# A change to a kernel

A Trainium2 kernel in Tile for eight cores. Each change is traced through the code before it is run; then its result is given, and at the end why.

## The inputs

From the reference program:

~~~python
kernel_name = 'mk_decoder_postln_d1_seqx_r4_85ff9e'
~~~

The reference program's inputs, by name, type and shape, before any split over the cores:

~~~text
x: bfloat16 [32, 128, 256]
ctx_1024: bfloat16 [32, 128, 256]
L0_attn_W_in: bfloat16 [1024, 256]
L0_attn_W_conv: bfloat16 [512, 1, 4]
L0_attn_b_conv: bfloat16 [512]
L0_attn_W_x: bfloat16 [32, 512]
L0_attn_W_dt: bfloat16 [512, 512]
L0_attn_b_dt: bfloat16 [512]
L0_attn_W_out: bfloat16 [256, 512]
L0_attn_A_log: bfloat16 [512, 16]
L0_attn_D: bfloat16 [512]
L0_xattn_w_q: bfloat16 [256, 256]
L0_xattn_b_q: bfloat16 [256]
L0_xattn_w_k: bfloat16 [256, 256]
L0_xattn_b_k: bfloat16 [256]
L0_xattn_w_v: bfloat16 [256, 256]
L0_xattn_b_v: bfloat16 [256]
L0_xattn_w_o: bfloat16 [256, 256]
L0_xattn_b_o: bfloat16 [256]
L0_ffn_w1: bfloat16 [1024, 256]
L0_ffn_b1: bfloat16 [1024]
L0_ffn_w2: bfloat16 [256, 1024]
L0_ffn_b2: bfloat16 [256]
~~~

## The kernel

This version passes the check below.

~~~python
import concourse.bass as bass
import concourse.tile as tile
from concourse import mybir
from concourse.replica_groups import PhysicalAddress, get_dma_mask_from_physical, logical_to_physical_core_id
BF = mybir.dt.bfloat16
FP16 = mybir.dt.float16
F32 = mybir.dt.float32
I32 = mybir.dt.int32
I8 = mybir.dt.int8
U8 = mybir.dt.uint8
AF = mybir.ActivationFunctionType
ALU = mybir.AluOpType
AX = mybir.AxisListType
ET = mybir.EngineType
GROUPS = [list(range(8))]
ATT_ORDER = '''
Yeh:2 A1a:0 A1a:1 A1b:0 A1c:0 V:0 A1d:0 Ypm:2 A1b:1 A1e:0 Ve:0 A1c:1 A1d:1 Yg:2 A1e:1 A1f:0
A1a:2 A1f:1 A2a:0 A1b:2 A1a:3 A2b:0 A1c:2 A1d:2 A2c:0 A1b:3 A1e:2 Bm:0:0 A1c:3 A2d:0 A1d:3 A1f:2
Bm:0:1 A1e:3 A2e:0 A2a:2 A2a:1 A1f:3 A2b:2 B:0:0 A2b:1 A2a:3 Br:0:0 A2c:1 B:0:1 A2d:1 Bm:1:0 A2e:1
A2c:2 Br:0:1 B:1:0 A2d:2 Br:1:0 A2b:3 C1a:0 Bm:1:1 B:1:1 A2e:2 Bm:2:0 Br:1:1 A2c:3 B:2:0 A2d:3 C1b:0
Bm:2:1 Br:2:0 B:2:1 C1a:1 V:2 Br:2:1 Cm:0:0 C2:0:0 Ve:2 V:3 E:0:0 C1b:1 Cm:0:1 C2:0:1 A2e:3 Bm:3:1
S:0:0 E:0:1 B:3:1 Ve:3 Bm:3:0 S:0:1 Br:3:1 B:3:0 C1a:2 Br:3:0 Cm:1:0 C2:1:0 D1a:0 E:1:0 C1b:2 Cm:1:1
C2:1:1 D1b:0 C1a:3 D1c:0 S:1:0 E:1:1 Cm:2:0 V:1 C1b:3 D2a:0 C2:2:0 Ve:1 Cm:2:1 S:1:1 C2:2:1 D2b:0
E:2:0 D2c:0 D1a:1 E:2:1 S:2:0 Cm:3:1 D1b:1 D1c:1 C2:3:1 D2d:0 S:2:1 D2a:1 Cm:3:0 E:3:1 D2e:0 D2h:0
D2f:0 C2:3:0 D2g:0 D2b:1 D1a:2 E:3:0 D2n:0 D1b:2 D1c:2 D2j:0 D2i:0 D1a:3 D2a:2 D2c:1 D1b:3 D2b:2
D1c:3 D2c:2 D2d:1 D2a:3 D2e:1 D2f:1 D2d:2 D2b:3 D2g:1 D2e:2 D2c:3 D2h:2 D2f:2 D2h:1 D2g:2 D2d:3
D2n:1 D2e:3 D2n:2 D2f:3 D2j:1 D2i:1 D2g:3 D2h:3 D2j:2 D2i:2 D2i:3 D2n:3 D2j:3
'''
def input_shard_spec():
    b = ("core_a", "core_b", "hbm")
    return {"x": (b, None, None), "ctx_1024": (b, None, None),
            "L0_ffn_w1": (b, None), "L0_ffn_w2": (b, None), "L0_ffn_b2": (b,)}
def kernel(tc, ins, outs):
    nc = tc.nc
    out = outs[0]
    pe, dve, act, pool, sp = nc.tensor, nc.vector, nc.scalar, nc.gpsimd, nc.sync
    with (
        tc.sbuf_pool(name="c", bufs=1) as C,
        tc.sbuf_pool(name="w", bufs=2) as W,
    ):
        manual = tc.manual_schedule(engines={ET.PE, ET.Activation, ET.DVE, ET.Pool})
        manual.__enter__()
        start_pool = tc.psum_pool(name="ps", bufs=8)
        PS = start_pool.__enter__()
        def misc0(shape, dt=F32):
            return PS.tile(shape, dt, name="s")
        xT = C.tile([128, 2, 2, 256], BF, name="xT")
        winT = C.tile([128, 2, 1024], BF, name="winT")
        wdtT = C.tile([128, 4, 512], BF, name="wdtT")
        wxT = C.tile([128, 4, 16], BF, name="wxT")
        woutT = C.tile([128, 4, 256], BF, name="woutT")
        ctxT = C.tile([128, 2, 512], BF, name="ctxT")
        x_sb = C.tile([128, 4, 256], BF, name="x_sb")
        wconv = C.tile([128, 4, 4], BF, name="wconv")
        alog = C.tile([128, 4, 16], BF, name="alog")
        vec0 = C.tile([4, 128], BF, name="vec0")
        vec = C.tile([16, 128], BF, name="vec")
        wq = C.tile([128, 2, 256], BF, name="wq")
        wk = C.tile([128, 2, 256], BF, name="wk")
        wv = C.tile([128, 2, 256], BF, name="wv")
        wo = C.tile([128, 2, 256], BF, name="wo")
        rows = C.tile([1, 4, 256], BF, name="rows")
        w1 = C.tile([128, 256], BF, name="w1")
        w2 = C.tile([32, 1024], BF, name="w2")
        b2bc = C.tile([128, 32], BF, name="b2bc")
        W_in = ins["L0_attn_W_in"]
        for u in range(2):
            act.dma_start(x_sb[u * 64:(u + 1) * 64], ins["x"][:, :, :].rearrange("b (k u) c -> u k b c", u=2)[u])
        act.dma_start(wconv[:], ins["L0_attn_W_conv"][:, :, :].rearrange("(o p) u k -> p o (u k)", p=128))
        act.dma_start(vec0[:], ins["L0_attn_b_conv"][:].rearrange("(o p) -> o p", p=128))
        act.dma_start(alog[:], ins["L0_attn_A_log"][:, :].rearrange("(o p) n -> p o n", p=128))
        for h in range(2):
            sp.dma_start_transpose(winT[:, :, h * 512:(h + 1) * 512], W_in[h * 512:(h + 1) * 512, :])
        sp.dma_start_transpose(wdtT[:, :, 0:256], ins["L0_attn_W_dt"][0:256, :])
        sp.dma_start_transpose(wdtT[:, :, 256:512], ins["L0_attn_W_dt"][256:512, :])
        sp.dma_start_transpose(wxT[:], ins["L0_attn_W_x"][16:32, :])
        for i, (n, k) in enumerate((("L0_attn_b_dt", 4), ("L0_attn_D", 4), ("L0_ffn_b1", 8))):
            sp.dma_start(vec[4 * i:4 * i + k, :], ins[n][:].rearrange("(o p) -> o p", p=128))
        sp.dma_start(w1[:], ins["L0_ffn_w1"][:, :])
        sp.dma_start(w2[:], ins["L0_ffn_w2"][:, :])
        sp.dma_start(b2bc[:], ins["L0_ffn_b2"][:].rearrange("(u c) -> u c", u=1).to_broadcast((128, 32)))
        sp.dma_start_transpose(ctxT[:], ins["ctx_1024"][:, :, :].rearrange("b t c -> (b t) c"))
        sp.dma_start_transpose(woutT[:], ins["L0_attn_W_out"][:, :])
        for t, n in ((wk, "w_k"), (wv, "w_v"), (wq, "w_q"), (wo, "w_o")):
            sp.dma_start(t[:], ins["L0_xattn_" + n][:, :].rearrange("(o p) c -> p o c", p=128))
        for i, n in enumerate(("b_q", "b_k", "b_v", "b_o")):
            sp.dma_start(rows[0:1, i, :], ins["L0_xattn_" + n][:].rearrange("(u c) -> u c", u=1))
        idf = C.tile([128, 128], F32, name="idf")
        idb = C.tile([128, 128], BF, name="idb")
        idk = C.tile([128, 64], BF, name="idk")
        onesf = C.tile([128, 128], F32, name="onesf")
        onesb = C.tile([1, 512], BF, name="onesb")
        zero = C.tile([128, 512], BF, name="zero")
        maskq = C.tile([128, 4, 128], BF, name="maskq")
        maskk = C.tile([128, 4, 128], BF, name="maskk")
        xpad = C.tile([128, 3, 2, 4, 66], BF, name="xpad")
        xnat = C.tile([128, 4, 132], BF, name="xnat")
        hhs = [C.tile([128, 1025], BF, name=f"hh{i}") for i in range(3)]
        dve.memset(zero[:], 0.0)
        pool.memset(onesf[:], 1.0)
        pool.affine_select(idb[:], onesf[:], pattern=[[1, 128]], compare_op=ALU.is_equal, fill=0.0, base=0, channel_multiplier=-1)
        pool.memset(xpad[:, :, :, :, 0:2], 0.0)
        pool.memset(xnat[:, :, 0:4], 0.0)
        for u in range(2):
            s = slice(u * 64, (u + 1) * 64)
            pool.tensor_copy(idk[s], idb[s, s])
        pool.affine_select(idf[:], onesf[:], pattern=[[1, 128]], compare_op=ALU.is_equal, fill=0.0, base=0, channel_multiplier=-1)
        for t in hhs:
            pool.memset(t[:, 0:1], 0.0)
        pool.memset(onesb[:], 1.0)
        neghalf = C.tile([128, 1], F32, name="neghalf")
        pool.memset(neghalf[:], -0.5)
        c1024 = C.tile([128, 1], F32, name="c1024")
        pool.memset(c1024[:], 1024.0)
        eps = C.tile([128, 1], F32, name="eps")
        pool.memset(eps[:], 1.0e-5)
        euler = C.tile([128, 16], F32, name="euler")
        pool.memset(euler[:], 2.718281828459045)
        tbl = C.tile([128, 1], F32, name="tbl")
        act.activation(tbl[:], zero[:, 0:1], AF.Silu)
        pw = misc0([128, 512])
        def warm(n):
            for _ in range(n):
                pe.matmul(pw[:], zero[:, 0:128], zero[:], start=True, stop=True)
        warm(7)
        xps = misc0([128, 2, 4, 128], BF)
        for c in range(2):
            for b in range(4):
                pe.transpose(xps[:, c, b, :], x_sb[:, b, c * 128:(c + 1) * 128], idb[:])
        xTv = xT[:].rearrange("p c u (b k) -> p c b u k", b=4)
        for c in range(2):
            src = xps[:, c].rearrange("p b (u k) -> p b u k", u=2)
            dve.tensor_copy(xTv[:, c], src)
        vecT = C.tile([128, 20], F32, name="vecT")
        wcf = C.tile([128, 4, 4], F32, name="wcf")
        dconv = C.tile([128, 3, 4, 128], BF, name="dconv")
        dve.tensor_copy(wcf[:], wconv[:])
        for k in range(4):
            dve.tensor_scalar(dconv[:, 0, k, :], idb[:], wcf[:, 0, k:k + 1], None, ALU.mult)
        for k in range(4):
            pool.tensor_scalar(dconv[:, 1, k, :], idb[:], wcf[:, 1, k:k + 1], 1.0, ALU.mult, ALU.mult)
        for k in range(4):
            pool.tensor_scalar(dconv[:, 2, k, :], idb[:], wcf[:, 2, k:k + 1], 1.0, ALU.mult, ALU.mult)
        Aneg = [C.tile([128, n], F32, name=f"Aneg{n}") for n in (16, 48)]
        pool.tensor_tensor(Aneg[0][:], euler[:], alog[:, 0, :], ALU.pow)
        pool.tensor_scalar(Aneg[0][:], Aneg[0][:], -1.0, 1.0, ALU.mult, ALU.mult)
        xs = C.tile([128, 4, 4, 2, 64], BF, name="xs")
        g = C.tile([128, 4, 512], BF, name="g")
        TAPS = (((1, 2), (0, 1), (1, 1), (0, 0)), ((0, 1), (1, 1), (0, 0), (1, 0)))
        def xin(d):
            ps = misc0([128, 512])
            for c in range(2):
                pe.matmul(ps[:], winT[:, c, d * 128:(d + 1) * 128], xT[:, c].rearrange("p u t -> p (u t)"), start=(c == 0), stop=(c == 1))
            if d < 3:
                (dve.tensor_copy if d == 2 else act.copy)(xpad[:, d, :, :, 2:66], ps[:].rearrange("p (u b k) -> p u b k", u=2, b=4))
            else:
                dve.tensor_copy(xnat[:, :, 4:132].rearrange("p b (k u) -> p u b k", u=2), ps[:].rearrange("p (u b k) -> p u b k", u=2, b=4))
        def conv(d):
            out_v = xs[:, d].rearrange("p b u k -> p u b k")
            if d < 3:
                ps = misc0([128, 512])
                for u in range(2):
                    for k, (s, sh) in enumerate(TAPS[u]):
                        pe.matmul(ps[:, u * 256:(u + 1) * 256], dconv[:, d, k, :], xpad[:, d, s, :, 2 - sh:66 - sh], start=(k == 0 and u == 0), stop=(k == 3 and u == 1))
                act.activation(out_v, ps[:].rearrange("p (u b k) -> p u b k", u=2, b=4), AF.Silu, bias=vecT[:, d:d + 1])
            else:
                acc = W.tile([128, 4, 128], F32, name="acc", bufs=1)
                dve.tensor_scalar(acc[:], xnat[:, :, 1:129], wcf[:, d, 0:1], None, ALU.mult)
                for k in range(1, 4):
                    dve.scalar_tensor_tensor(acc[:], xnat[:, :, 1 + k:129 + k], wcf[:, d, k:k + 1], acc[:], ALU.mult, ALU.add)
                return lambda: act.activation(out_v, acc[:].rearrange("p b (k u) -> p u b k", u=2), AF.Silu, bias=vecT[:, d:d + 1])
        def res(d):
            ps = misc0([128, 512])
            for c in range(2):
                pe.matmul(ps[:], winT[:, c, 512 + d * 128:640 + d * 128], xT[:, c].rearrange("p u t -> p (u t)"), start=(c == 0), stop=(c == 1))
            act.activation(g[:, d, :], ps[:], AF.Silu)
        def dtmm(ps, d, k):
            pe.matmul(ps.rearrange("p (u b k) -> p u b k", u=2, b=4), wdtT[:, k, d * 128:(d + 1) * 128], xs[:, k].rearrange("p b u k -> p u b k"), start=(k == 0), stop=(k == 3))
        wall = C.tile([128, 8, 644], BF, name="wall")
        w18 = C.tile([128, 256], I8, name="w18")
        w28 = C.tile([32, 1024], I8, name="w28")
        w1q = C.tile([128, 256], BF, name="w1q")
        w2q = C.tile([32, 1024], BF, name="w2q")
        w1s = C.tile([128, 2], F32, name="w1s")
        w2s = C.tile([32, 2], F32, name="w2s")
        dd = C.tile([32, 2, 32], F32, name="dd")
        pay = C.tile([128, 644], BF, name="pay")
        def ffn_scales():
            dve.tensor_reduce(w1s[:, 0:1], w1[:], AX.X, ALU.max, apply_absolute_value=True)
            dve.tensor_reduce(w2s[:, 0:1], w2[:], AX.X, ALU.max, apply_absolute_value=True)
            for s in (w1s, w2s):
                dve.tensor_scalar(s[:, 0:1], s[:, 0:1], 1.0e-8, 1.0 / 127.0, ALU.max, ALU.mult)
                dve.reciprocal(s[:, 1:2], s[:, 0:1])
            dve.tensor_copy(pay[:, 512:514].bitcast(F32), w1s[:, 0:1])
            for i in range(2):
                dve.tensor_scalar(dd[:, i, :], idf[0:32, 0:32], w2s[:, i:i + 1], None, ALU.mult)
        def ffn_quant(step):
            if step == 0:
                pool.tensor_scalar(w18[:], w1[:], w1s[:, 1:2], 1.0, ALU.mult, ALU.mult)
                pool.tensor_copy(w1q[:], w18[:])
            else:
                pool.tensor_scalar(w28[:], w2[:], w2s[:, 1:2], 1.0, ALU.mult, ALU.mult)
                pool.tensor_scalar(w2q[:], w28[:], w2s[:, 0:1], 1.0, ALU.mult, ALU.mult)
        for d in (0, 3, 1, 2):
            xin(d)
            if d == 0:
                psv = misc0([128, 20], BF)
                pe.transpose(psv[:, 0:4], vec0[:], idb[0:4, 0:4])
                dve.tensor_copy(vecT[:, 0:4], psv[:, 0:4])
        conv(0), conv(1)
        c3 = conv(3)
        ffn_scales()
        ffn_quant(0), ffn_quant(1)
        conv(2)
        res(0), res(1)
        c3()
        dtp = [misc0([128, 512])[:] for _ in range(2)]
        for k in range(2):
            dtmm(dtp[0], 0, k)
        res(2), res(3)
        for k in range(2, 4):
            dtmm(dtp[0], 0, k)
        pe.transpose(psv[:, 4:20], vec[:], idb[0:16, 0:16])
        dve.tensor_copy(vecT[:, 4:20], psv[:, 4:20])
        Bs = C.tile([128, 4, 4, 4], BF, name="Bs")
        diagB = C.tile([128, 4, 16, 64], BF, name="diagB", tag="bigB")
        bsum = C.tile([128, 4], F32, name="bsum")
        dsum = C.tile([64, 4, 64], BF, name="dsum")
        def mk_diag(eng, q):
            eng.tensor_tensor(diagB[:, q], idk[:].unsqueeze(1).to_broadcast((128, 16, 64)),
                              Bs[:, q].rearrange("p b n -> p (b n)").unsqueeze(2).to_broadcast((128, 16, 64)), ALU.mult)
        dtv = C.tile([128, 4, 3, 256], F32, name="dtv", tag="bigA")
        uu = C.tile([128, 4, 4, 2, 64], BF, name="uu")
        uT = C.tile([128, 4, 4, 128], BF, name="uT")
        for d in range(4):
            if d == 1:
                for k in range(4):
                    dtmm(dtp[1], 1, k)
            elif d > 1:
                dtp.append(misc0([128, 512])[:])
                for k in range(4):
                    dtmm(dtp[d], d, k)
            act.activation(dtv[:, d, 0:2, :].rearrange("p u t -> p (u t)"), dtp[d], AF.Softplus, bias=vecT[:, 4 + d:5 + d])
        ps = misc0([128, 4, 16])
        for b in range(4):
            for k in range(4):
                pe.matmul(ps[:, b, :], xs[:, k, b].rearrange("p u k -> p (u k)"), wxT[:, k, :], start=(k == 0), stop=(k == 3))
        dve.tensor_copy(Bs[:].rearrange("p g b n -> p b g n"), ps[:].rearrange("p b (g n) -> p b g n", g=4))
        mk_diag(pool, 0)
        for q in range(1, 4):
            mk_diag(pool, q)
        def u_mul(d):
            dve.tensor_tensor(uu[:, d].rearrange("p b u k -> p u b k"), dtv[:, d, 0:2, :].rearrange("p u (b k) -> p u b k", b=4), xs[:, d].rearrange("p b u k -> p u b k"), ALU.mult)
            dve.tensor_tensor(dtv[:, d, 2, :], dtv[:, d, 0, :], dtv[:, d, 1, :], ALU.add)
            dve.memset(dtv[:, d].rearrange("p s (b k) -> p s b k", b=4)[:, 0:3:2, :, 0:1], 1.0e30)
        def u_transpose(d, ps):
            for b in range(4):
                pe.transpose(ps[:, b, :], uu[:, d, b].rearrange("p u k -> p (u k)"), idb[:])
        u_mul(0)
        ps = misc0([128, 4, 128], BF)
        u_transpose(0, ps)
        dve.tensor_copy(uT[:, 0], ps[:])
        dve.tensor_reduce(bsum[:], Bs[:].rearrange("p g b n -> p b g n"), AX.XY, ALU.add)
        dve.tensor_tensor(dsum[:], idk[0:64].unsqueeze(1).to_broadcast((64, 4, 64)),
                          bsum[0:64].unsqueeze(2).to_broadcast((64, 4, 64)), ALU.mult)
        warm(6)
        for d in range(1, 4):
            u_mul(d)
        dD = C.tile([128, 4, 128], BF, name="dD")
        for d in range(4):
            pool.tensor_scalar(dD[:, d, :], idb[:], vecT[:, 8 + d:9 + d], 1.0, ALU.mult, ALU.mult)
        wps = {}
        def ffn_weights(step):
            if step == 0:
                wps[0] = ps = scan_misc([128, 512], BF)
                for c in range(2):
                    pe.transpose(ps[:, c * 128:(c + 1) * 128], w1q[:, c * 128:(c + 1) * 128], idb[:])
                for f in range(8):
                    pe.transpose(ps[:, 256 + f * 32:288 + f * 32], w2q[:, f * 128:(f + 1) * 128], idb[0:32, 0:32])
            elif step == 1:
                dve.tensor_copy(pay[:, 0:512], wps[0][:])
                wps[1] = ps = scan_misc([128, 2, 32])
                pe.matmul(ps[:].rearrange("p i c -> p (i c)"), onesf[0:32, :], dd[:].rearrange("p i c -> p (i c)"), start=True, stop=True)
            else:
                ps = wps[1]
                dve.tensor_copy(pay[:, 514:578].bitcast(F32), ps[:, 0, :])
                dve.tensor_tensor(pay[:, 578:642].bitcast(F32), ps[:, 1, :], b2bc[:], ALU.mult)
                with tc.collective(replica_groups=GROUPS, shared_outs=[wall[:]], sems=1) as cc:
                    (recv,) = cc.sems
                    inc = cc.remote_dma_broadcast_einops(wall[:], pay[:], remote_sem=recv, repeat="R p f -> S p R f")
                    cc.wait_inc(recv, inc, acquire=[wall[:]])
        pool.memset(pay[:, 642:644], 0.0)
        wqp = C.tile([128, 2, 16, 32], BF, name="wqp")
        wkp = C.tile([128, 2, 16, 32], BF, name="wkp")
        bqp = C.tile([1, 16, 32], BF, name="bqp")
        bkp = C.tile([1, 16, 32], BF, name="bkp")
        va = C.tile([128, 4, 16, 17], BF, name="va")
        kT = C.tile([128, 4, 512], BF, name="kT")
        msel = [C.tile([128, 4, 4, 32], BF, name=f"msel{i}") for i in range(2)]
        def pool_prep(step):
            hd = lambda t: t.rearrange("p (h e) -> p h e", h=16)
            if step == 0:
                for t in (wkp, bkp, bqp):
                    pool.memset(t[:], 0.0)
            elif step == 1:
                pool.memset(wqp[:], 0.0)
                pool.tensor_copy(bkp[:, :, 0:16], hd(rows[:, 1, :]))
                pool.memset(bkp[:, :, 16:17], -1.0)
            elif step == 2:
                for c in range(2):
                    pool.tensor_copy(wkp[:, c, :, 0:16], hd(wk[:, c, :]))
            elif step == 3:
                for c in range(2):
                    pool.tensor_scalar(wqp[:, c, :, 0:16], hd(wq[:, c, :]), 0.25, 1.0, ALU.mult, ALU.mult)
                pool.tensor_scalar(bqp[:, :, 0:16], hd(rows[:, 0, :]), 0.25, 1.0, ALU.mult, ALU.mult)
            elif step == 4:
                pool.memset(va[:], 1.0)
            elif step in (6, 9):
                pool.memset(msel[step // 9][:], 0.0)
            elif step == 10:
                zv = zero[:].rearrange("p (g u k) -> p g u k", g=4, u=2)
                pool.affine_select(maskk[:].rearrange("p g (u k) -> p g u k", u=2), zv, pattern=[[0, 4], [1, 2], [2, 64]], compare_op=ALU.is_ge, fill=-1.0e9, base=0, channel_multiplier=-1)
            elif step == 5:
                pool.memset(sel0[:], 0.0)
                pool.memset(sel0[0:1, :], 1.0)
                pool.memset(borow[:], 0.0)
            elif step in (7, 8):
                u = step - 7
                q = slice(u * 64, u * 64 + 64)
                z = zero[:].rearrange("p (g t) -> p g t", g=4)
                pool.affine_select(maskq[q], z[q], pattern=[[0, 4], [-1, 128]], compare_op=ALU.is_ge, fill=-1.0e9, base=u, channel_multiplier=2)
        def scan_misc(shape, dt=F32):
            return PM.tile(shape, dt, name="pk", bufs=1)
        kps = {}
        bcol = C.tile([128, 10], F32, name="bcol")
        bvc = C.tile([128, 2], BF, name="bvc")
        sel0 = C.tile([128, 128], BF, name="sel0")
        borow = C.tile([128, 256], BF, name="borow")
        bps = {}
        def bias_prep(step):
            if step == 0:
                bps[0] = ps = scan_misc([128, 10])
                for i, t in enumerate((bqp, bkp)):
                    for gr in range(4):
                        pe.matmul(ps[:, 4 * i + gr:4 * i + gr + 1], t[:, gr * 4:gr * 4 + 4, :].rearrange("p h e -> p (h e)"), onesb[:, 0:1], start=True, stop=True)
                for c in range(2):
                    pe.matmul(ps[:, 8 + c:9 + c], rows[:, 2, c * 128:(c + 1) * 128], onesb[:, 0:1], start=True, stop=True)
            elif step == 1:
                dve.tensor_copy(bcol[:], bps[0][:])
                dve.tensor_copy(bvc[:], bcol[:, 8:10])
                bps[1] = ps = scan_misc([1, 256])
                for c in range(2):
                    pe.matmul(ps[:], bvc[:, c:c + 1], wo[:, c, :], start=(c == 0), stop=False)
                pe.matmul(ps[:], onesb[:, 0:1], rows[:, 3, :], start=False, stop=True)
            else:
                dve.tensor_copy(borow[0:1, :], bps[1][:])
        def kmm(gr, tag):
            kps[gr] = ps = PM.tile([128, 512], F32, name=tag, bufs=2 if tag == "pa" else 1)
            for c in range(2):
                pe.matmul(ps[:], wkp[:, c, gr * 4:gr * 4 + 4, :].rearrange("p h e -> p (h e)"), ctxT[:, c, :], start=(c == 0), stop=(c == 1))
        def kev(gr):
            act.activation(kT[:, gr, :], kps[gr][:], AF.Identity, bias=bcol[:, 4 + gr:5 + gr])
        def vals(b):
            ps = misc([128, 256])
            for c in range(2):
                pe.matmul(ps[:], ctxT[:, c, b * 128:(b + 1) * 128], wv[:, c, :], start=(c == 0), stop=(c == 1))
            act.copy(va[:, b, :, 0:16], ps[:].rearrange("p (h e) -> p h e", h=16))
        yg = C.tile([128, 4, 4, 2, 64], BF, name="yg")
        N = 16
        dA, b0p, b1p, ehs, yps = {}, {}, {}, {}, {}
        def exps(i):
            d, q = divmod(i, 4)
            dA[i] = W.tile([128, 3, 4, 4, 64], BF, name="dA", bufs=4)
            for n in range(4):
                col = (d * 16 + q * 4 + n) if d == 0 else ((d - 1) * 16 + q * 4 + n)
                act.activation(dA[i][:, :, :, n, :], dtv[:, d].rearrange("p s (b k) -> p s b k", b=4), AF.Exp, scale=Aneg[min(d, 1)][:, col:col + 1])
        def bmm(i, u):
            d, q = divmod(i, 4)
            if u:
                b1p[i] = big()
                if i in (2, 3):
                    for _ in range(2):
                        pe.matmul(b1p[i][:, 0, :], zero[:, 0:128], zero[:], start=True, stop=True)
            else:
                b0p[i] = [PM.tile([128, 512], F32, name="pa") for _ in range(2)]
                if i >= 13:
                    for t in b0p[i][:1]:
                        pe.matmul(t[:], zero[:, 0:128], zero[:], start=True, stop=True)
            for b in range(4):
                o = slice((b % 2) * 256, (b % 2) * 256 + 256)
                dst = b1p[i][:, b // 2, o] if u else b0p[i][b // 2][:, o]
                s = slice(u * 64, u * 64 + 64)
                pe.matmul(dst, uT[s, d, b, :], diagB[s, q, b * 4:(b + 1) * 4, :].rearrange("p n k -> p (n k)"), start=(b % 2 == 0), stop=(u == 0 and b % 2 == 1))
        def ab(i):
            t = W.tile([128, 2, 512], BF, name="ab")
            for h in range(2):
                dve.tensor_tensor(t[:, h, :], dA[i][:, 1, 2 * h:2 * h + 2].rearrange("p b n k -> p (b n k)"), b0p[i][h][:], ALU.mult)
                pe.matmul(b1p[i][:, h, :], idb[:], t[:, h, :], start=False, stop=True)
        def scan(i):
            dve.tensor_tensor_scan(hhs[i % 3][:, 1:1025], dA[i][:, 2].rearrange("p b n k -> p (b n k)"),
                                   b1p[i][:].rearrange("p i f -> p (i f)"), 0.0, ALU.mult, ALU.add)
            ehs[i] = W.tile([128, 4, 4, 64], BF, name="eh")
            w = 4 if i < N - 2 else 2
            for b in range(0, 4, w):
                pool.tensor_tensor(ehs[i][:, b:b + w].rearrange("p b n k -> p (b n k)"), dA[i][:, 0, b:b + w].rearrange("p b n k -> p (b n k)"),
                                   hhs[i % 3][:, b * 256:(b + w) * 256], ALU.mult)
        def ysum(i):
            d, q = divmod(i, 4)
            if q == 0:
                halves = ((0, 4, "py"),) if d < 3 else ((0, 2, "py"), (2, 4, "pk"))
                yps[d] = [(slice(lo, hi), PM.tile([128, 2, hi - lo, 64], F32, name=name, bufs=1)) for lo, hi, name in halves]
            for k in range(len(yps[d])):
                ysum_part(i, k)
        def ysum_part(i, part):
            d, q = divmod(i, 4)
            bs, ps = yps[d][part]
            if q == 0:
                pe.matmul(ps[:], dD[:, d, :], xs[:, d, bs].rearrange("p b u k -> p u b k"), start=True, stop=False)
                for b in range(bs.start, bs.stop):
                    pe.matmul(ps[:, 0, b - bs.start, :], uT[0:64, d, b, :], dsum[:, b, :], start=False, stop=False)
            hv = hhs[i % 3][:, 1:1025].rearrange("p (b n k) -> p b n k", b=4, n=4)
            for n in range(4):
                pe.matmul(ps[:, 1], idb[:], hv[:, bs, n, :], start=False, stop=False)
            for n in range(4):
                pe.matmul(ps[:, 0], idb[:], ehs[i][:, bs, n, :], start=False, stop=(q == 3 and n == 3))
        def gate(d, part):
            bs, ps = yps[d][part]
            dve.tensor_tensor(yg[:, d, bs].rearrange("p b u k -> p u b k"), ps[:], g[:, d].rearrange("p (u b k) -> p u b k", u=2, b=4)[:, :, bs], ALU.mult)
        def last_scan(b):
            i, o = N - 1, b * 256
            dve.tensor_tensor_scan(hhs[i % 3][:, 1 + o:513 + o], dA[i][:, 2, b:b + 2].rearrange("p b n k -> p (b n k)"),
                                   b1p[i][:, b // 2, :], 0.0, ALU.mult, ALU.add)
        def last_even(b):
            i, o = N - 1, b * 256
            if b == 0:
                ehs[i] = W.tile([128, 4, 4, 64], BF, name="eh")
            dve.tensor_tensor(ehs[i][:, b:b + 2].rearrange("p b n k -> p (b n k)"), dA[i][:, 0, b:b + 2].rearrange("p b n k -> p (b n k)"), hhs[i % 3][:, o:o + 512], ALU.mult)
        def last_sum(b):
            ysum_part(N - 1, b // 2)
        def last_gate(b):
            gate(3, b // 2)
        start_pool.__exit__(None, None, None)
        main_pool = tc.psum_pool(name="pm", bufs=2)
        PM = main_pool.__enter__()
        def big():
            return PM.tile([128, 2, 512], F32, name="pb")
        ups = {}
        pw = PM.tile([128, 512], F32, name="pk", bufs=1)
        exps(0)
        bmm(0, 0), bmm(0, 1)
        warm(15)
        ups[1] = PM.tile([128, 2, 4, 128], BF, name="py", bufs=1)
        for d in (1, 2):
            u_transpose(d, ups[1][:, d - 1])
        ab(0)
        dve.tensor_copy(uT[:, 1:3], ups[1][:])
        exps(1)
        bmm(1, 0)
        warm(4)
        for i in range(N + 1):
            if i + 2 < N:
                exps(i + 2)
            if i == 0:
                act.activation(Aneg[1][:], alog[:, 1:4, :].rearrange("p a b -> p (a b)"), AF.Exp)
            if i + 1 < N:
                bmm(i + 1, 1)
            if i == 0:
                ups[3] = PM.tile([128, 4, 128], BF, name="py", bufs=1)
                u_transpose(3, ups[3])
                warm(2)
                scan(0)
            if i + 1 < N:
                ab(i + 1)
            if i == 0:
                dve.tensor_copy(uT[:, 3], ups[3][:])
            if i == 1:
                dve.tensor_scalar(Aneg[1][:], Aneg[1][:], -1.0, None, ALU.mult)
            if i in (5, 9, 13):
                gate(i // 4 - 1, 0)
            if 0 < i < N - 1:
                scan(i)
            pool_prep(i)
            if i + 2 < N:
                bmm(i + 2, 0)
            if 1 <= i < N - 1:
                ysum(i - 1)
            elif i == N - 1:
                ysum_part(i - 1, 0)
            if 4 <= i <= 6:
                bias_prep(i - 4)
            if i == 6:
                kmm(0, "pk")
            elif i == 8:
                kev(0)
                kmm(1, "pk")
            elif i == 10:
                kev(1)
            if 10 <= i <= 12:
                ffn_weights(i - 10)
            if i == 14:
                for gr in (2, 3):
                    kmm(gr, "pa")
                    kev(gr)
        last_scan(0), last_even(0), last_sum(0)
        ysum_part(N - 2, 1)
        last_scan(2), last_gate(0)
        banks = [0]
        def misc(shape, dt=F32):
            banks[0] += 1
            name, bufs = (("pk", 1), ("pa", 2), ("py", 1), ("pa", 2))[banks[0] % 4]
            return PM.tile(shape, dt, name=name, bufs=bufs)
        x1 = C.tile([128, 4, 256], BF, name="x1")
        x2 = C.tile([128, 4, 256], F32, name="x2")
        x2T = C.tile([128, 2, 4, 128], F32, name="x2T")
        cmb = C.tile([128, 4], F32, name="cmb")
        T = {}
        def small(b, name, shape, dt=F32, bufs=4):
            T[b, name] = W.tile(shape, dt, name=name, bufs=bufs)
            return T[b, name][:]
        KF = lambda b, j, gr: kT[32 * j:32 * j + 32, gr, b * 128:(b + 1) * 128]
        pend = [0]
        def X(n):
            pend[0] += n
        def warm_tile(ap):
            for _ in range(pend[0]):
                pe.matmul(ap, zero[:, 0:128], zero[:, 0:ap.shape[-1]], start=True, stop=True)
            pend[0] = 0
        def A1a(b):
            T[b, "w"] = ps = misc([128, 256])
            warm_tile(ps[:])
            pe.matmul(ps[:], idb[:], x_sb[:, b, :], start=True, stop=False)
            for k in range(4):
                pe.matmul(ps[:], yg[:, k, b].rearrange("p u k -> p (u k)"), woutT[:, k, :], start=False, stop=(k == 3))
        def stats(b, src, n):
            dve.bn_stats(small(b, "st" + n, [128, 6]), T[b, src][:])
        def aggr(b, n):
            dve.bn_aggr(small(b, "mv" + n, [128, 2]), T[b, "st" + n][:])
        def addeps(b, n):
            dve.tensor_scalar(small(b, "ve" + n, [128, 1]), T[b, "mv" + n][:, 1:2], 1.0e-5, None, ALU.add)
        def rstd(b, n):
            pool.tensor_tensor(small(b, "rs" + n, [128, 1]), T[b, "ve" + n][:], neghalf[:], ALU.pow)
        def A1b(b): stats(b, "w", "1")
        def A1c(b): aggr(b, "1")
        def A1d(b): addeps(b, "1")
        def A1e(b): rstd(b, "1")
        def A1f(b):
            dve.tensor_scalar(x1[:, b, :], T[b, "w"][:], T[b, "mv1"][:, 0:1], T[b, "rs1"][:], ALU.subtract, ALU.mult)
        def A2a(b):
            T[b, "t"] = ps = misc([128, 2, 128], BF)
            for c in range(2):
                pe.transpose(ps[:, c, :], x1[:, b, c * 128:(c + 1) * 128], idb[:])
        def A2b(b):
            act.copy(small(b, "x1T", [128, 2, 128], BF), T[b, "t"][:])
        def A2c(b):
            T[b, "qp"] = ps = misc([128, 4, 128])
            warm_tile(ps[:].rearrange("p a b -> p (a b)"))
            for gr in range(4):
                for c in range(2):
                    pe.matmul(ps[:, gr, :], wqp[:, c, gr * 4:gr * 4 + 4, :].rearrange("p h e -> p (h e)"), T[b, "x1T"][:, c, :], start=(c == 0), stop=(c == 1))
        def A2d(b):
            q = small(b, "qT", [128, 4, 128], BF)
            for gr in range(2):
                act.activation(q[:, gr, :], T[b, "qp"][:, gr, :], AF.Identity, bias=bcol[:, gr:gr + 1])
        def A2e(b):
            for gr in range(2, 4):
                dve.tensor_scalar(T[b, "qT"][:, gr, :], T[b, "qp"][:, gr, :], bcol[:, gr:gr + 1], None, ALU.add)
        def V(b):
            T[b, "v"] = ps = misc([128, 256])
            warm_tile(ps[:])
            for c in range(2):
                pe.matmul(ps[:], ctxT[:, c, b * 128:(b + 1) * 128], wv[:, c, :], start=(c == 0), stop=(c == 1))
        def Ve(b):
            act.copy(va[:, b, :, 0:16], T[b, "v"][:].rearrange("p (h e) -> p h e", h=16))
        def Bm(b, jj):
            T[b, jj, "s"] = s = big()
            warm_tile(s[:, 0, :])
            for j2 in range(2):
                pe.matmul(s[:, j2, :], idb[:], maskq[:].rearrange("p a b -> p (a b)"), start=True, stop=False)
        def B(b, jj):
            for gr in range(4):
                for j2 in range(2):
                    j = jj * 2 + j2
                    pe.matmul(T[b, jj, "s"][:, j2, gr * 128:(gr + 1) * 128], T[b, "qT"][32 * j:32 * j + 32, gr, :], KF(b, j, gr), start=False, stop=(gr == 3))
        def Br(b, jj):
            dve.tensor_reduce(msel[b % 2][:].rearrange("p g j e -> p j g e")[:, jj * 2:jj * 2 + 2, :, 16:17],
                              T[b, jj, "s"][:].rearrange("p j (g k) -> p j g k", g=4), AX.X, ALU.max)
        def C1a(b):
            T[b, "c"] = ps = misc([128, 4, 128], BF)
            for gr in range(4):
                pe.transpose(ps[:, gr, :], msel[b % 2][:, gr].rearrange("p j e -> p (j e)"), idb[:])
        def C1b(b):
            dve.tensor_tensor(small(b, "qT2", [128, 4, 128], BF), T[b, "qT"][:], T[b, "c"][:], ALU.add)
        def Cm(b, jj):
            T[b, jj, "e"] = s = big()
            if b == 3:
                for j2 in range(2):
                    pe.matmul(s[:, j2, :], idb[:], maskk[:].rearrange("p a b -> p (a b)"), start=True, stop=False)
        def C2(b, jj):
            warm_tile(T[b, jj, "e"][:, 0, :])
            for gr in range(4):
                for j2 in range(2):
                    j = jj * 2 + j2
                    pe.matmul(T[b, jj, "e"][:, j2, gr * 128:(gr + 1) * 128], KF(b, j, gr), T[b, "qT2"][32 * j:32 * j + 32, gr, :], start=(gr == 0 and b < 3), stop=(gr == 3))
        def E(b, jj):
            if (b, "pT") not in T:
                T[b, "pT"] = W.tile([128, 4, 4, 128], BF, name="pT", tag="dA", bufs=4)
            act.activation(T[b, "pT"][:, jj * 2:jj * 2 + 2].rearrange("p j g q -> p (j g q)"), T[b, jj, "e"][:].rearrange("p j f -> p (j f)"), AF.Exp)
        def S(b, jj):
            pv = T[b, "pT"][:, jj * 2:jj * 2 + 2].rearrange("p j g (u k) -> p (j g) u k", u=2)
            pool.affine_select(pv, pv, pattern=[[0, 8], [1, 2], [2, 64]], compare_op=ALU.is_ge, fill=0.0, base=0, channel_multiplier=-1)
        def D1a(b):
            T[b, "o"] = ps = misc([128, 16, 17])
            for h in range(16):
                pe.matmul(ps[:, h, :], T[b, "pT"][:, h % 4, h // 4, :], va[:, b, h, :], start=True, stop=True)
        def D1b(b):
            dve.reciprocal(small(b, "rec", [128, 16, 1]), T[b, "o"][:, :, 16:17])
        def D1c(b):
            dve.tensor_tensor(small(b, "on", [128, 16, 16], BF), T[b, "o"][:, :, 0:16], T[b, "rec"][:].to_broadcast((128, 16, 16)), ALU.mult)
        def D2a(b):
            T[b, "u"] = ps = misc([128, 2, 128], BF)
            for c in range(2):
                pe.transpose(ps[:, c, :], T[b, "on"][:].rearrange("p h e -> p (h e)")[:, c * 128:(c + 1) * 128], idb[:])
        def D2b(b):
            act.copy(small(b, "oT", [128, 2, 128], BF), T[b, "u"][:])
        def D2c(b):
            T[b, "r"] = ps = misc([128, 256])
            warm_tile(ps[:])
            pe.matmul(ps[:], idb[:], x1[:, b, :], start=True, stop=False)
            pe.matmul(ps[:], sel0[:], borow[:], start=False, stop=False)
            for c in range(2):
                pe.matmul(ps[:], T[b, "oT"][:, c, :], wo[:, c, :], start=False, stop=(c == 1))
        def D2d(b): stats(b, "r", "2")
        def D2e(b): aggr(b, "2")
        def D2f(b): addeps(b, "2")
        def D2g(b): rstd(b, "2")
        def D2h(b):
            dve.tensor_reduce(small(b, "pm", [128, 1]), T[b, "r"][:], AX.X, ALU.max)
        def D2i(b):
            dve.tensor_scalar(cmb[:, b:b + 1], T[b, "pm"][:], T[b, "mv2"][:, 0:1], T[b, "rs2"][:], ALU.subtract, ALU.mult)
        def D2n(b):
            pool.tensor_scalar(small(b, "nm", [128, 1]), T[b, "mv2"][:, 0:1], T[b, "rs2"][:], -1.0, ALU.mult, ALU.mult)
        def D2j(b):
            act.activation(x2[:, b, :], T[b, "r"][:], AF.Identity, scale=T[b, "rs2"][:], bias=T[b, "nm"][:])
        def Ta(b):
            T[b, "x"] = ps = misc([128, 2, 128])
            for c in range(2):
                pe.transpose(ps[:, c, :], x2[:, b, c * 128:(c + 1) * 128], idf[:])
        def Tb(b):
            act.activation(x2T[:, :, b, :], T[b, "x"][:], AF.Relu)
        PIECES = dict(X=X, Yeh=last_even, Ypm=last_sum, Yg=last_gate, A1a=A1a, A1b=A1b, A1c=A1c, A1d=A1d, A1e=A1e, A1f=A1f, A2a=A2a, A2b=A2b, A2c=A2c, A2d=A2d, A2e=A2e,
                      V=V, Ve=Ve, Bm=Bm, B=B, Br=Br, C1a=C1a, C1b=C1b, Cm=Cm, C2=C2, E=E, S=S, D1a=D1a, D1b=D1b, D1c=D1c,
                      D2a=D2a, D2b=D2b, D2c=D2c, D2d=D2d, D2e=D2e, D2f=D2f, D2g=D2g, D2h=D2h, D2i=D2i, D2n=D2n, D2j=D2j, Ta=Ta, Tb=Tb)
        for piece in ATT_ORDER.split():
            name, *args = piece.split(":")
            PIECES[name](*map(int, args))
        fps = {}
        side = [big() for _ in range(2)]
        pw2 = side[0][:, 0, :]
        def warm2(n):
            for _ in range(n):
                pe.matmul(pw2, zero[:, 0:128], zero[:], start=True, stop=True)
        def send_max(cm, tag):
            tp = side[1][:, 0, 0:128]
            pe.matmul(tp, cm.to_broadcast((128, 128)), idf[:], start=True, stop=True)
            mine = C.tile([128, 1], F32, name="mine" + tag)
            every = C.tile([128, 8, 1], F32, name="every" + tag)
            dve.tensor_reduce(mine[:], tp, AX.X, ALU.max)
            with tc.collective(replica_groups=GROUPS, shared_outs=[every[:]], sems=1) as cc:
                (recv,) = cc.sems
                inc = cc.remote_dma_broadcast_einops(every[:], mine[:], remote_sem=recv, repeat="R p f -> S p R f")
                cc.wait_inc(recv, inc, acquire=[every[:]])
            return every
        def scale_of(every, tag):
            r = C.tile([128, 2], F32, name="res" + tag)
            gm = C.tile([128, 1], F32, name="gm" + tag)
            dve.tensor_reduce(gm[:], every[:].rearrange("p r u -> p (r u)"), AX.X, ALU.max)
            dve.tensor_scalar(r[:, 0:1], gm[:], 1.0e-8, 1.0 / 255.0, ALU.max, ALU.mult)
            dve.reciprocal(r[:, 1:2], r[:, 0:1])
            return r
        w1sc = wall[:, :, 512:514].bitcast(F32)
        iw1 = C.tile([128, 8], F32, name="iw1")
        b1w = C.tile([128, 8], F32, name="b1w")
        cm1 = C.tile([128, 1], F32, name="cm1")
        q16 = C.tile([128, 2, 512], FP16, name="q16")
        q1T = C.tile([128, 2, 512], BF, name="q1T")
        sc1 = C.tile([128, 8, 1], F32, name="sc1")
        bi1 = C.tile([128, 8], I32, name="bi1")
        bf1 = C.tile([128, 8], F32, name="bf1")
        bs1 = C.tile([128, 8], F32, name="bs1")
        dve.tensor_reduce(cm1[:], cmb[:], AX.X, ALU.max)
        warm2(4)
        ev1 = send_max(cm1[:], "a")
        for b in range(4):
            ps = misc([128, 2, 128])
            for c in range(2):
                pe.transpose(ps[:, c, :], x2[:, b, c * 128:(c + 1) * 128], idf[:])
            act.activation(x2T[:, :, b, :], ps[:], AF.Relu)
        warm2(6)
        dve.reciprocal(iw1[:].unsqueeze(2), w1sc)
        dve.tensor_tensor(b1w[:], vecT[:, 12:20], iw1[:], ALU.mult)
        s1 = scale_of(ev1, "a")
        x2f = x2T[:].rearrange("p c b t -> p c (b t)")
        act.activation(q16[:, 0, 0:256], x2f[:, 0, 0:256], AF.Identity, scale=s1[:, 1:2], bias=c1024[:])
        dve.tensor_scalar(q16[:, 0, 256:512], x2f[:, 0, 256:512], s1[:, 1:2], 1024.0, ALU.mult, ALU.add)
        act.activation(q16[:, 1, 0:256], x2f[:, 1, 0:256], AF.Identity, scale=s1[:, 1:2], bias=c1024[:])
        dve.tensor_scalar(q1T[:, 0], q16[:, 0], 1279.0, -1024.0, ALU.min, ALU.add)
        dve.tensor_scalar(q16[:, 1, 256:512], x2f[:, 1, 256:512], s1[:, 1:2], 1024.0, ALU.mult, ALU.add)
        dve.tensor_scalar(q1T[:, 1], q16[:, 1], 1279.0, -1024.0, ALU.min, ALU.add)
        pool.tensor_scalar(bi1[:], b1w[:], s1[:, 1:2], 1.0, ALU.mult, ALU.mult)
        pool.tensor_scalar(sc1[:], w1sc, s1[:, 0:1], 1.0, ALU.mult, ALU.mult)
        pool.tensor_copy(bf1[:], bi1[:])
        pool.tensor_tensor(bs1[:].unsqueeze(2), bf1[:].unsqueeze(2), sc1[:], ALU.mult)
        h = C.tile([128, 8, 512], F32, name="h", tag="bigA")
        hm = C.tile([128, 8], F32, name="hm")
        hmr = C.tile([128, 8], F32, name="hmr")
        order = tuple(range(8))
        def f1mm(f, c):
            if f not in fps:
                fps[f] = misc([128, 512])
            pe.matmul(fps[f][:], wall[:, f, c * 128:(c + 1) * 128], q1T[:, c], start=(c == 0), stop=(c == 1))
        for i, f in enumerate(order):
            if i == 0:
                for g4 in order[:4]:
                    f1mm(g4, 0)
            if i >= 4:
                f1mm(f, 0)
            f1mm(f, 1)
            dve.tensor_reduce(hm[:, f:f + 1], fps[f][:], AX.X, ALU.max)
            act.activation(h[:, f, :], fps[f][:], AF.Relu, bias=bs1[:, f:f + 1], scale=sc1[:, f])
        act.activation(tbl[:], zero[:, 0:1], AF.Sqrt)
        dve.tensor_tensor(hm[:], hm[:], bf1[:], ALU.add)
        dve.tensor_tensor(hmr[:].unsqueeze(2), hm[:].unsqueeze(2), sc1[:], ALU.mult)
        cm2 = C.tile([128, 1], F32, name="cm2")
        dve.tensor_reduce(cm2[:], hmr[:], AX.X, ALU.max)
        ev2 = send_max(cm2[:], "b")
        warm2(8)
        s2 = scale_of(ev2, "b")
        sw2 = wall[:, :, 514:578].bitcast(F32)
        bi2 = C.tile([128, 8, 32], I32, name="bi2")
        bs2 = C.tile([128, 8, 32], F32, name="bs2")
        h16 = C.tile([128, 8, 512], FP16, name="h16")
        hq = C.tile([128, 8, 512], BF, name="hq", tag="bigB")
        bk = lambda b: slice(b * 128, (b + 1) * 128)
        def quant(eng, b, lo, hi):
            src, dst = h[:, lo:hi, bk(b)], h16[:, lo:hi, bk(b)]
            if eng is act:
                act.activation(dst, src, AF.Identity, scale=s2[:, 1:2], bias=c1024[:])
            else:
                eng.tensor_scalar(dst, src, s2[:, 1:2], 1024.0, ALU.mult, ALU.add)
        def clip(b):
            dve.tensor_scalar(hq[:, :, bk(b)], h16[:, :, bk(b)], 1279.0, -1024.0, ALU.min, ALU.add)
        ops2 = [misc([128, 256]) for b in range(4)]
        def f2mm(b):
            for f in range(8):
                pe.matmul(ops2[b][:], hq[:, f, bk(b)], wall[:, :, 256 + f * 32:288 + f * 32], start=(f == 0), stop=False)
            pe.matmul(ops2[b][:], idf[:], bs2[:].rearrange("p r c -> p (r c)"), start=False, stop=True)
        every = [W.tile([128, 8, 256], BF, name="every", tag="dA", bufs=4)[:] for b in range(4)]
        ot = [C.tile([128, 256], BF, name=f"ot{b}")[:] for b in range(4)]
        gather = tc.collective(replica_groups=GROUPS, shared_outs=every, sems=4)
        cc = gather.__enter__()
        pool.tensor_scalar(bi2[:], wall[:, :, 578:642].bitcast(F32), s2[:, 1:2], 1.0, ALU.mult, ALU.mult)
        pool.tensor_copy(bs2[:], bi2[:])
        pool.tensor_tensor(bs2[:], bs2[:], sw2, ALU.mult)
        ln = {}
        def ln3(b, step):
            if step == "z":
                ln[b] = [W.tile([128, k], F32, name=n, bufs=4) for n, k in (("z", 256), ("st", 6), ("mv3", 2), ("sd", 1), ("rs3", 2))]
            z, st, mv, sd, rs = ln[b]
            if step == "z":
                dve.scalar_tensor_tensor(z[:], ops2[b][:], s2[:, 0:1], x2[:, b], ALU.mult, ALU.add)
            elif step == "s":
                dve.bn_stats(st[:], z[:])
            elif step == "a":
                dve.bn_aggr(mv[:], st[:])
                act.activation(sd[:], mv[:, 1:2], AF.Sqrt, bias=eps[:])
            else:
                dve.reciprocal(rs[:, 0:1], sd[:])
                dve.tensor_scalar(rs[:, 1:2], mv[:, 0:1], rs[:, 0:1], -1.0, ALU.mult, ALU.mult)
                act.activation(ot[b], z[:], AF.Identity, scale=rs[:, 0:1], bias=rs[:, 1:2])
        for b in range(4):
            quant(act, b, 0, 4 if b < 2 else 6)
        for piece in "q0 p0 q1 p1 z0 q2 s0 a0 p2 r0 q3 z1 p3 s1 a1 z2 r1 s2 a2 z3 r2 s3 a3 r3".split():
            step, b = piece[0], int(piece[1])
            if step == "q":
                quant(dve, b, 4 if b < 2 else 6, 8)
            elif step == "p":
                clip(b)
                f2mm(b)
            else:
                ln3(b, step)
        ov = out[:, :, :].rearrange("(r b) (k u) c -> b u k r c", r=8, u=2)
        split = lambda ap: ap.rearrange("(u k) ... -> u k ...", u=2)
        for arm in tc.SwitchCoreId([ET.Pool, ET.SP], n=128):
            rank = arm.logical % 8
            chip = arm.logical - rank
            phys = [logical_to_physical_core_id(chip + r, arm.node_id_4) for r in range(8)]
            masks = [get_dma_mask_from_physical(p, phys[0]) for p in phys]
            to = PhysicalAddress.from_phys(phys[0], node_id=arm.node_id_4)
            for b in range(4):
                if b or rank:
                    cc.remote_dma(every[b][:, rank, :], ot[b], remote_sem=cc.sems[b], pid=to.pnc, routing_id=to.rid, dma_engine_mask=masks[rank])
            if rank == 0:
                for b in range(4):
                    cc.wait_inc(cc.sems[b], sum(bin(m).count("1") for m in masks[0 if b else 1:]), acquire=[every[b]])
                halves = [slice(u * 64, u * 64 + 64) for u in range(2)]
                for u in range(2):
                    sp.dma_start(ov[0, u, :, 0], ot[0][halves[u]])
                for b in range(4):
                    r = slice(0 if b else 1, 8)
                    for u in range(2):
                        sp.dma_start(ov[b, u, :, r], every[b][halves[u], r])
        gather.__exit__(None, None, None)
        manual.__exit__(None, None, None)
        main_pool.__exit__(None, None, None)
~~~

## The check

Each version is built for the chip and then run in the instruction-level simulator with its race detector on. The run must end, and the outputs must be finite and agree with the reference within bounds. A version can fail by a data race, a semaphore race, a deadlock, NaN or inf, wrong values, a read of memory that it has not written, or a refusal by the build. The simulator fills memory that was never written with NaN and refuses most reads of bytes that still belong to an earlier tile. Tile gives a tile its slot at its first write; tiles of one tag take their slots in the order in which the code first writes them, while other ready work may be reordered; a deadlock over slots is found when the kernel is built.

## Change 1, to the kernel above

~~~diff
--- before.py
+++ after.py
@@ -241,6 +241,15 @@
                 for k in range(4):
                     dtmm(dtp[d], d, k)
             act.activation(dtv[:, d, 0:2, :].rearrange("p u t -> p (u t)"), dtp[d], AF.Softplus, bias=vecT[:, 4 + d:5 + d])
+        act.activation(tbl[:], zero[:, 0:1], AF.Exp)
+        def u_mul(d):
+            dve.tensor_tensor(uu[:, d].rearrange("p b u k -> p u b k"), dtv[:, d, 0:2, :].rearrange("p u (b k) -> p u b k", b=4), xs[:, d].rearrange("p b u k -> p u b k"), ALU.mult)
+            dve.tensor_tensor(dtv[:, d, 2, :], dtv[:, d, 0, :], dtv[:, d, 1, :], ALU.add)
+            dve.memset(dtv[:, d].rearrange("p s (b k) -> p s b k", b=4)[:, 0:3:2, :, 0:1], 1.0e30)
+        def u_transpose(d, ps):
+            for b in range(4):
+                pe.transpose(ps[:, b, :], uu[:, d, b].rearrange("p u k -> p (u k)"), idb[:])
+        u_mul(0)
         ps = misc0([128, 4, 16])
         for b in range(4):
             for k in range(4):
@@ -249,14 +258,6 @@
         mk_diag(pool, 0)
         for q in range(1, 4):
             mk_diag(pool, q)
-        def u_mul(d):
-            dve.tensor_tensor(uu[:, d].rearrange("p b u k -> p u b k"), dtv[:, d, 0:2, :].rearrange("p u (b k) -> p u b k", b=4), xs[:, d].rearrange("p b u k -> p u b k"), ALU.mult)
-            dve.tensor_tensor(dtv[:, d, 2, :], dtv[:, d, 0, :], dtv[:, d, 1, :], ALU.add)
-            dve.memset(dtv[:, d].rearrange("p s (b k) -> p s b k", b=4)[:, 0:3:2, :, 0:1], 1.0e30)
-        def u_transpose(d, ps):
-            for b in range(4):
-                pe.transpose(ps[:, b, :], uu[:, d, b].rearrange("p u k -> p (u k)"), idb[:])
-        u_mul(0)
         ps = misc0([128, 4, 128], BF)
         u_transpose(0, ps)
         dve.tensor_copy(uT[:, 0], ps[:])
~~~

### Trace

1. Hunk 1 adds `act.activation(tbl[:], zero[:, 0:1], AF.Exp)` after the four Softplus activations. It also places `u_mul`, `u_transpose` and the call `u_mul(0)` ahead of the tile `ps = misc0([128, 4, 16])`. Buffers: `tbl`, `zero`, `uu[:, 0]`, `dtv[:, 0]`, `xs[:, 0]`. Hunk 2 removes the same definitions and the call from behind `mk_diag`. No tag, pool, shape or semaphore changes.

2. The new activation: `tbl` is `C.tile([128, 1], F32)`, written earlier by `act.activation(tbl[:], zero[:, 0:1], AF.Silu)` and later by the `AF.Sqrt` one. Nothing reads `tbl`. The input `zero` is [128, 512] BF, filled by `dve.memset(zero[:], 0.0)`, and the Silu activation already read it. exp(0) = 1, finite. A bf16 SBUF input and an fp32 SBUF output are ordinary for ScalarE. The write after write on `tbl` is on one engine and Tile tracks the tile's accesses, so it supplies whatever order is needed.

3. Does the Exp call leave the wrong table active for a later function? The Trainium skill's ScalarE page says the compiler back end puts a load before every activation that needs one. The next ACT work is `exps(0)`, with `AF.Exp`, so the call only brings that load forward. Values do not depend on it.

4. Names: does `u_mul` use anything not yet bound? It uses `uu`, `dtv`, `xs`; `uu` and `dtv` are created just above the `for d in range(4)` loop, and `xs` before `xin`. `u_transpose` uses `pe`, `uu`, `idb`, all bound. The later callers `u_mul(d)` for d = 1..3 and `u_transpose(d, ups[1][:, d - 1])` stand after the new definitions.

5. Data for `u_mul(0)`: it reads `dtv[:, 0, 0:2, :]`, written by the Softplus activation at d = 0 earlier in code order, and `xs[:, 0]`, written by `conv(0)`. Both producers precede it in both versions, so the tracked RAW waits exist. It writes `uu[:, 0]`, `dtv[:, 0, 2, :]` and then 1.0e30 in slots 0 and 2 at k = 0. The order sum, then memset is unchanged: `dtv[:, 0, 0, :]` is read by both tensor_tensor calls before the memset overwrites its column.

6. Could an instruction that stood between the old and new place touch those bytes? Between them are the `wxT` matmuls reading `xs`, the `dve.tensor_copy(Bs...)`, and four `mk_diag(pool, q)`, which read `idk`, `Bs` and write `diagB`. `diagB` has tag "bigB" and `dtv` tag "bigA", so they share no slot. None reads `uu` or `dtv`. The matmuls only read `xs`, as `u_mul` does.

7. Manual schedule: engines PE, ACT, DVE and Pool keep code order. Can the DVE order now deadlock? DVE does `u_mul(0)` first, then the `Bs` copy. `u_mul(0)` waits on ACT's Softplus 0, which waits on `dtmm(dtp[0], 0, k)` and `vecT[:, 4:20]`. That vecT copy is earlier on DVE, so no cycle. PE's `wxT` matmuls wait on `xs` and a PSUM slot, neither of which comes from `u_mul(0)`'s successors. ACT's Exp waits on nothing new.

8. PSUM slots of tag "s", bufs 8. First-write order: pw, xps, xin(0), psv, xin(3), xin(1), xin(2), conv(0), conv(1), conv(2), res(0), res(1), dtp[0], res(2), res(3), dtp[1], dtp[2], dtp[3], the [128, 4, 16] tile, then the [128, 4, 128] tile. `dtp[1]` is called before res(2) but first written in the loop. The move leaves this whole order as it was, since `u_mul` touches no PSUM. `pw` is still used by `warm(6)` after the transposes, and so holds one slot as before. Each other slot's release comes from readers such as Softplus on ACT and the `Bs` copy on DVE. Does the [128, 4, 128] tile wait on something behind itself on PE? Its predecessors' readers are ACT and DVE instructions already issued ahead; `u_transpose(0, ps)` then needs `uu` from `u_mul(0)`, now even earlier.

9. The variable `ps`: `u_mul` does not use it, and `u_transpose(0, ps)` still follows `ps = misc0([128, 4, 128], BF)`. The Bs copy still reads the [128, 4, 16] tile before rebinding.

10. DVE quadrant hazards: every operand of `u_mul(0)` starts at partition 0, as do the `Bs` copy's operands, so the two-input hang condition has no different-quadrant pair here.

11. Weighing: the riskiest new access is the earlier read of `dtv[:, 0, 0:2, :]`, closed by the Softplus line that precedes it in code and is tracked by Tile. The dummy Exp writes an unread tile. No fault was found; the forecast is a pass with unchanged values.

Verdict before the run: it passes the check (chance of passing: 96 in 100).

### Result

The version passed the check.

## Why change 1 passed

A near version produced NaN or inf:

~~~text
concourse.bass_interp.WorkerFailure: Worker process crashed during simulation: 3 (exit code 1), 4 (exit code 1), 5 (exit code 1), 6 (exit code 1), 7 (exit code 1), 8 (exit code 1)
Worker 3 raised bass_rust.NonfiniteError: st1_1137 has 256 nonfinite elements, 33.33333333333333%
(The other workers' errors are in this exception's `raised`, and on stderr.)
~~~

From that version to this one:

~~~diff
--- before.py
+++ after.py
@@ -244,7 +244,7 @@
         act.activation(tbl[:], zero[:, 0:1], AF.Exp)
         def u_mul(d):
+            dve.tensor_tensor(uu[:, d].rearrange("p b u k -> p u b k"), dtv[:, d, 0:2, :].rearrange("p u (b k) -> p u b k", b=4), xs[:, d].rearrange("p b u k -> p u b k"), ALU.mult)
             dve.tensor_tensor(dtv[:, d, 2, :], dtv[:, d, 0, :], dtv[:, d, 1, :], ALU.add)
             dve.memset(dtv[:, d].rearrange("p s (b k) -> p s b k", b=4)[:, 0:3:2, :, 0:1], 1.0e30)
-            dve.tensor_tensor(uu[:, d].rearrange("p b u k -> p u b k"), dtv[:, d, 0:2, :].rearrange("p u (b k) -> p u b k", b=4), xs[:, d].rearrange("p b u k -> p u b k"), ALU.mult)
         def u_transpose(d, ps):
             for b in range(4):
~~~

The most fragile place is inside the moved `u_mul`. Its last line writes 1.0e30 into slots 0 and 2 of `dtv[:, d]` at `k = 0` for every `b`, so that the later Exp, scaled by the negative `Aneg`, gives 0 at the start of each sequence. `uu` reads slots 0 and 1 (`dtv[:, d, 0:2, :]`), and slot 2 is the sum of those two. Slot 0 is therefore both a true step size and a place for the marker. The product must read it before the memset writes it. The sum is less exposed: taken after the memset, it would still round to 1.0e30 at that column, which is the value slot 2 is to hold there.

The passing version keeps product, sum, memset in that order, and the call `u_mul(0)` still follows the Softplus activations that fill the slots.

The near version differs only by putting the `uu` line last. `uu` then takes 1.0e30 times `xs` at one column per `b`. Likely that value passes through `uT`, `bmm`, the scan and `yg` into `A1a`, and `bn_stats` overflows when it squares. The message fits: `st1` is [128, 6], 768 elements, and 256 of them are 33.33%, the count that two per partition would give. The message names the tile, not the path. Tile's dependency tracking orders accesses as the code writes them, so a wrong code order gives wrong data and no race. The added Exp writes `tbl`, which nothing reads.

On a chip. No chip run of this version is shown, and a pass in the simulator leaves that open.

The trace in hindsight. The forecast was right. Step 5 decided it: it traced the write of `dtv` slots 0 and 2 and noted that slot 0 "is read by both tensor_tensor calls before the memset overwrites its column". Steps 6 and 7 close the new place of the call: nothing passed over touches `uu` or `dtv`, and DVE's wait leads back only to work issued earlier. The run settles the slot question of step 8 and the DVE order of step 7. Step 11 named the early read of the Softplus output as the riskiest access; the near version shows that the memset order beside it mattered too.

To carry over. When a helper that puts a marker into a buffer is moved or reordered, check that every read of the true values in that buffer stands before the marker's write, since Tile keeps the order written and reports no race for a wrong one.
